# Router logits of the expert stage: swapped matmul operands, an ACT copy, a PE turn back, and a reordered DVE logit step

A Trainium2 kernel in raw Bass, reviewed for correctness before it was run.

## The reference

~~~python
import numpy as np
import jax
import jax.numpy as jnp
def _softmax(x, axis=-1):
    return jax.nn.softmax(x, axis=axis)
def _gelu(x):
    return jax.nn.gelu(x, approximate=True)
def _silu(x):
    return jax.nn.silu(x)
def _sigmoid(x):
    return jax.nn.sigmoid(x)
def _layernorm(x, axis=-1, eps=1e-05):
    m = jnp.mean(x, axis=axis, keepdims=True)
    v = jnp.var(x, axis=axis, keepdims=True)
    return (x - m) / jnp.sqrt(v + eps)
def _scatter_add(tgt, idx, src, axis=0):
    return tgt.at[idx].add(src)
def _segment_sum(src, seg, n):
    return jax.ops.segment_sum(src, seg, n)
kernel_name = 'mk_gnn_ffn_d1_gnn_r32_e99859'
def setup_inputs(seed: int=0):
    np.random.seed(seed)
    _w = jnp.asarray
    def _rec_inputs():
        import jax
        import jax.numpy as jnp
        _gk = jax.random.key(seed)
        x = -0.0002117 + 1 * jax.random.normal(jax.random.fold_in(_gk, 1), (10000, 512), jnp.float32)
        _s = jax.random.randint(jax.random.fold_in(_gk, 2), (5000,), 0, 10000, jnp.int32)
        _d = jax.random.randint(jax.random.fold_in(_gk, 3), (5000,), 0, 10000, jnp.int32)
        _loop = jnp.arange(10000, dtype=jnp.int32)
        src = jnp.concatenate([_s, _d, _loop])
        dst = jnp.concatenate([_d, _s, _loop])
        _o = jnp.argsort(dst, stable=True)
        src = src[_o]
        dst = dst[_o]
        return (x, src, dst)
    x, src, dst = _rec_inputs()
    def _L0_gnn_setup():
        import jax, jax.numpy as jnp
        import numpy as np
        N_NODES = 50000
        N_EDGES = 25000
        IN_C = 512
        HID_C = 512
        def _sage_layer(x, src, dst, Wl, bl, Wr, a):
            n = x.shape[0]
            msg = x[src]
            agg = jax.ops.segment_sum(msg, dst, num_segments=n)
            deg = jax.ops.segment_sum(jnp.ones((src.shape[0],), x.dtype), dst, num_segments=n)
            agg = agg / jnp.maximum(deg, 1.0)[:, None]
            out = agg @ Wl + bl + x @ Wr
            return jnp.where(out >= 0, out, a * out)
        key = jax.random.key(seed)
        ks = jax.random.split(key, 16)
        x = jax.random.normal(ks[0], (N_NODES, IN_C), dtype=jnp.float32)
        edge_index = jax.random.randint(ks[1], (2, N_EDGES), 0, N_NODES, dtype=jnp.int64)
        inp = {'x': x, 'edge_index': edge_index}
        dims = [(IN_C, HID_C), (HID_C, HID_C), (HID_C, HID_C)]
        for i, (ci, co) in enumerate(dims):
            s = 1.0 / np.sqrt(ci)
            inp[f'Wl{i}'] = jax.random.uniform(ks[2 + 4 * i], (ci, co), jnp.float32, -s, s)
            inp[f'bl{i}'] = jax.random.uniform(ks[3 + 4 * i], (co,), jnp.float32, -s, s)
            inp[f'Wr{i}'] = jax.random.uniform(ks[4 + 4 * i], (ci, co), jnp.float32, -s, s)
            inp[f'a{i}'] = jnp.full((co,), 0.25, dtype=jnp.float32)
        return inp
    _L0_gnn_all = _L0_gnn_setup()
    _L0_gnn_in = {k: v for k, v in _L0_gnn_all.items() if k in ('Wl0', 'bl0', 'Wr0', 'a0', 'Wl1', 'bl1', 'Wr1', 'a1', 'Wl2', 'bl2', 'Wr2', 'a2')}
    del _L0_gnn_all
    def _L0_ffn_setup():
        import jax, jax.numpy as jnp
        import numpy as np
        B, T, D, F, E, K = (8, 1024, 512, 64, 8, 2)
        def _moe_forward(x, Wr, br, W1, b1, W2, b2):
            Bx, Tx, Dx = x.shape
            xf = x.reshape(-1, Dx)
            logits = xf @ Wr + br
            probs = jax.nn.softmax(logits, axis=-1)
            vals, idx = jax.lax.top_k(probs, K)
            cw = (jax.nn.one_hot(idx, E, dtype=x.dtype) * vals[..., None]).sum(axis=1)
            def body(acc, params):
                W1e, b1e, W2e, b2e, cwe = params
                h = jax.nn.relu(xf @ W1e + b1e)
                y = h @ W2e + b2e
                return (acc + cwe[:, None] * y, None)
            out, _ = jax.lax.scan(body, jnp.zeros_like(xf), (W1, b1, W2, b2, cw.T))
            return out.reshape(Bx, Tx, Dx)
        key = jax.random.key(seed)
        k0, k1, k2, k3 = jax.random.split(key, 4)
        s_d = 1.0 / np.sqrt(D)
        s_f = 1.0 / np.sqrt(F)
        return {'x': jax.random.normal(k0, (B, T, D), jnp.float32), 'Wr': jax.random.uniform(k1, (D, E), jnp.float32, -s_d, s_d), 'br': jnp.zeros((E,), jnp.float32), 'W1': jax.random.uniform(k2, (E, D, F), jnp.float32, -s_d, s_d), 'b1': jnp.zeros((E, F), jnp.float32), 'W2': jax.random.uniform(k3, (E, F, D), jnp.float32, -s_f, s_f), 'b2': jnp.zeros((E, D), jnp.float32)}
    _L0_ffn_all = _L0_ffn_setup()
    _L0_ffn_in = {k: v for k, v in _L0_ffn_all.items() if k in ('Wr', 'br', 'W1', 'b1', 'W2', 'b2')}
    del _L0_ffn_all
    return {'x': x, 'src': src, 'dst': dst, 'L0_gnn_Wl0': _L0_gnn_in['Wl0'], 'L0_gnn_bl0': _L0_gnn_in['bl0'], 'L0_gnn_Wr0': _L0_gnn_in['Wr0'], 'L0_gnn_a0': _L0_gnn_in['a0'], 'L0_gnn_Wl1': _L0_gnn_in['Wl1'], 'L0_gnn_bl1': _L0_gnn_in['bl1'], 'L0_gnn_Wr1': _L0_gnn_in['Wr1'], 'L0_gnn_a1': _L0_gnn_in['a1'], 'L0_gnn_Wl2': _L0_gnn_in['Wl2'], 'L0_gnn_bl2': _L0_gnn_in['bl2'], 'L0_gnn_Wr2': _L0_gnn_in['Wr2'], 'L0_gnn_a2': _L0_gnn_in['a2'], 'L0_ffn_Wr': _L0_ffn_in['Wr'], 'L0_ffn_br': _L0_ffn_in['br'], 'L0_ffn_W1': _L0_ffn_in['W1'], 'L0_ffn_b1': _L0_ffn_in['b1'], 'L0_ffn_W2': _L0_ffn_in['W2'], 'L0_ffn_b2': _L0_ffn_in['b2']}
def reference(x, src, dst, L0_gnn_Wl0, L0_gnn_bl0, L0_gnn_Wr0, L0_gnn_a0, L0_gnn_Wl1, L0_gnn_bl1, L0_gnn_Wr1, L0_gnn_a1, L0_gnn_Wl2, L0_gnn_bl2, L0_gnn_Wr2, L0_gnn_a2, L0_ffn_Wr, L0_ffn_br, L0_ffn_W1, L0_ffn_b1, L0_ffn_W2, L0_ffn_b2):
    import jax
    import jax.numpy as jnp
    def _L0_gnn_ref(x, edge_index, Wl0, bl0, Wr0, a0, Wl1, bl1, Wr1, a1, Wl2, bl2, Wr2, a2):
        import jax, jax.numpy as jnp
        import numpy as np
        N_NODES = 50000
        N_EDGES = 25000
        IN_C = 512
        HID_C = 512
        def _sage_layer(x, src, dst, Wl, bl, Wr, a):
            n = x.shape[0]
            msg = x[src]
            agg = jax.ops.segment_sum(msg, dst, num_segments=n)
            deg = jax.ops.segment_sum(jnp.ones((src.shape[0],), x.dtype), dst, num_segments=n)
            agg = agg / jnp.maximum(deg, 1.0)[:, None]
            out = agg @ Wl + bl + x @ Wr
            return jnp.where(out >= 0, out, a * out)
        src, dst = (edge_index[0], edge_index[1])
        x = _sage_layer(x, src, dst, Wl0, bl0, Wr0, a0)
        x = _sage_layer(x, src, dst, Wl1, bl1, Wr1, a1)
        x = _sage_layer(x, src, dst, Wl2, bl2, Wr2, a2)
        return x
    def _L0_ffn_ref(x, Wr, br, W1, b1, W2, b2):
        import jax, jax.numpy as jnp
        import numpy as np
        B, T, D, F, E, K = (8, 1024, 512, 64, 8, 2)
        def _moe_forward(x, Wr, br, W1, b1, W2, b2):
            Bx, Tx, Dx = x.shape
            xf = x.reshape(-1, Dx)
            logits = xf @ Wr + br
            probs = jax.nn.softmax(logits, axis=-1)
            vals, idx = jax.lax.top_k(probs, K)
            cw = (jax.nn.one_hot(idx, E, dtype=x.dtype) * vals[..., None]).sum(axis=1)
            def body(acc, params):
                W1e, b1e, W2e, b2e, cwe = params
                h = jax.nn.relu(xf @ W1e + b1e)
                y = h @ W2e + b2e
                return (acc + cwe[:, None] * y, None)
            out, _ = jax.lax.scan(body, jnp.zeros_like(xf), (W1, b1, W2, b2, cw.T))
            return out.reshape(Bx, Tx, Dx)
        return _moe_forward(x, Wr, br, W1, b1, W2, b2)
    edge_index = jnp.stack([src, dst])
    x = x + _L0_gnn_ref(_layernorm(x, axis=-1), edge_index, L0_gnn_Wl0, L0_gnn_bl0, L0_gnn_Wr0, L0_gnn_a0, L0_gnn_Wl1, L0_gnn_bl1, L0_gnn_Wr1, L0_gnn_a1, L0_gnn_Wl2, L0_gnn_bl2, L0_gnn_Wr2, L0_gnn_a2)
    x = x + _L0_ffn_ref(_layernorm(x, axis=-1)[None], L0_ffn_Wr, L0_ffn_br, L0_ffn_W1, L0_ffn_b1, L0_ffn_W2, L0_ffn_b2)[0]
    return x
_drawn_inputs = setup_inputs
def setup_inputs(seed=0):
    import zlib
    import numpy as np
    out = dict(_drawn_inputs(seed))
    spreads = {'L0_gnn_a0': (0.25, 0.6),
     'L0_gnn_a1': (0.25, 0.6),
     'L0_gnn_a2': (0.25, 0.6),
     'L0_ffn_br': (0.0, 0.1),
     'L0_ffn_b1': (0.0, 0.635),
     'L0_ffn_b2': (0.0, 0.1)}
    factors = {'L0_gnn_bl0': 7.775, 'L0_gnn_bl1': 4.666, 'L0_gnn_bl2': 2.689}
    for name, (base, spread) in spreads.items():
        noise = np.random.default_rng([zlib.crc32(name.encode()), seed]).standard_normal(out[name].shape)
        drawn = base * np.exp(spread * noise) if base else spread * noise
        out[name] = jnp.asarray(drawn.astype(out[name].dtype))
    for name, factor in factors.items():
        out[name] = (out[name] * factor).astype(out[name].dtype)
    return out
~~~

## The kernel before

This version passed the check below.

Parts that the change does not touch are left out, as marked.

~~~python
from contextlib import ExitStack
import concourse.bass as bass
from concourse import mybir
ALU = mybir.AluOpType
ACT = mybir.ActivationFunctionType
AX = mybir.AxisListType
F32 = mybir.dt.float32
F32R = mybir.dt.float32r
BF16 = mybir.dt.bfloat16
I32 = mybir.dt.int32
U32 = mybir.dt.uint32
P = 128
EPS = 1e-5
FAR = 1 << 22
STEP = 2.0 ** 12
UNDER = 1.0 - 2.0 ** -13
FIRST, LATE = 3, 9
RING = 8
AWAY = 26
def at(i, c, ring):
    return i * ring + c, c % ring, i + c // ring
def build(nc, x, src, dst, Wl, bl, Wr, al, Wg, bg, W1, b1, W2, b2, out):
    N, D = x.shape
    E = src.shape[0]
    X = W1.shape[0]
    F = W1.shape[2]
    C = D // P
    LAYERS = len(Wl)
    NT = -(-N // P)
    ET = -(-E // P)
    ER = E - (ET - 1) * P
    NR = N - (NT - 1) * P
    PAIRS = NT // 2
    assert D == 512 and X * F == 512 and X == 8 and NT == 2 * PAIRS + 1 and ET == 4 * PAIRS + 1
    EB = ET - P
    ZERO = ET * P
    BLOCKS = [(0, P), (1, EB)]
    def uses(slot):
        return PAIRS + (slot == 0)
    y_d = nc.dram_tensor("y_rows", (NT * P, D), F32, kind="Internal").ap()
    s_d = nc.dram_tensor("sum_rows", (ET * P + 1, D), F32, kind="Internal").ap()
    z_d = nc.dram_tensor("z_rows", (AWAY * P, D), F32, kind="Internal").ap()
    b2_d = nc.dram_tensor("b2_rows", (4 * X, D), F32, kind="Internal").ap()
    with ExitStack() as ctx:
        def sb(name, shape, dt=F32):
            return ctx.enter_context(nc.sbuf_tensor(name, shape, dt))
        def pb(name, shape, dt=F32):
            return ctx.enter_context(nc.psum_tensor(name, shape, dt))
        def sem(name):
            return ctx.enter_context(nc.semaphore(name))
# ... lines 51 to 53 left out
        res = sb("res", [P, NT, D])
        wz_at = nc.sbuf_base
        wz = sb("wz", [P, C, D])
        rows_at = nc.sbuf_base
        rows = sb("rows", [P, RING, D])
        wy_at = rows_at + 16 * D
        outs_at = nc.sbuf_base
        outs = sb("outs", [P, 4, D])
# ... lines 62 to 67 left out
        acol = sb("acol", [P, 2, C])
        ident = sb("ident", [P, P])
        iota = sb("iota", [P, P])
        lists_at = nc.sbuf_base
# ... lines 72 to 76 left out
        wgs = sb("wgs", [P, C, X])
        bgs = sb("bgs", [P, X])
        st = sb("st", [P, 2, 17])
        sm = sb("sm", [P, 2, 8 * X])
        LG, EX, TOP, CW, HIGH, LOW = (X * k for k in (0, 1, 2, 3, 4, 6))
        STAT, MEAN, VAR, RSTD, SHIFT, LOWEST, SUM, INV, IDX, TOPW = 0, 6, 7, 8, 9, 10, 11, 12, 13, 15
        op = sb("op", [P, 2, 8])
        LO, HI, DST, START, HEAD, BEGUN, NEXT, PREV = range(8)
# ... lines 85 to 88 left out
        cwT = nc.alloc_sbuf_tensor_at("cwT", [P, 2, P], F32R, offset=lists_at)
        highs = nc.alloc_sbuf_tensor_at("highs", [P, 4, D], F32R, offset=hw_at)
        up_raw = nc.alloc_sbuf_tensor_at("up_raw", [P, C, D], F32, offset=res_at)
        up_high = nc.alloc_sbuf_tensor_at("up_high", [P, C, D], F32R, offset=res_at)
        up_low = nc.alloc_sbuf_tensor_at("up_low", [P, C, D], F32R, offset=res_at + 16 * D)
        up_cross = nc.alloc_sbuf_tensor_at("up_cross", [P, C, D], F32R, offset=res_at + 32 * D)
        wg2 = nc.alloc_sbuf_tensor_at("wg2", [P, C, 2 * X], F32R, offset=res_at + 48 * D)
        twos = nc.alloc_sbuf_tensor_at("twos", [P, P], F32R, offset=res_at + 48 * D + 4 * P)
        b1s = nc.alloc_sbuf_tensor_at("b1s", [P, D], F32R, offset=res_at + 52 * D)
        b1raw, b1high = res[:, 24, :], res[:, 25, :]
        two_rows = res[:, 12, 2 * P:2 * P + 1]
        down_raw = nc.alloc_sbuf_tensor_at("down_raw", [P, C, D], F32, offset=res_at + 56 * D)
        down_high = nc.alloc_sbuf_tensor_at("down_high", [P, C, D], F32R, offset=res_at + 56 * D)
        down_low = nc.alloc_sbuf_tensor_at("down_low", [P, C, D], F32R, offset=res_at + 72 * D)
        down_cross = nc.alloc_sbuf_tensor_at("down_cross", [P, C, D], F32R, offset=res_at + 88 * D)
        h_high = nc.alloc_sbuf_tensor_at("h_high", [P, D], F32R, offset=wz_at)
        h_low = nc.alloc_sbuf_tensor_at("h_low", [P, D], F32R, offset=wz_at + 4 * D)
        h_cross = nc.alloc_sbuf_tensor_at("h_cross", [P, D], F32R, offset=wz_at + 8 * D)
        xhs = nc.alloc_sbuf_tensor_at("xhs", [P, 2, D], F32R, offset=wy_at)
        xls = nc.alloc_sbuf_tensor_at("xls", [P, 2, D], F32R, offset=wy_at + 8 * D)
        xcs = nc.alloc_sbuf_tensor_at("xcs", [P, 2, D], F32R, offset=hw_at)
        b2s = nc.alloc_sbuf_tensor_at("b2s", [P, D], F32R, offset=hw_at + 8 * D)
        avec = nc.alloc_sbuf_tensor_at("avec", [P, D], F32, offset=hw_at + 12 * D)
        wy = nc.alloc_sbuf_tensor_at("wy", [P, C, D], F32, offset=wy_at)
        w_high = nc.alloc_sbuf_tensor_at("w_high", [P, C, D], F32R, offset=wy_at)
        w_low = nc.alloc_sbuf_tensor_at("w_low", [P, C, D], F32R, offset=wz_at)
        w_part = nc.alloc_sbuf_tensor_at("w_part", [P, C, D], F32R, offset=outs_at)
        w_cross = nc.alloc_sbuf_tensor_at("w_cross", [P, C, D], F32R, offset=hw_at)
        x_high = nc.alloc_sbuf_tensor_at("x_high", [P, D], F32R, offset=hTs_at)
        x_low = nc.alloc_sbuf_tensor_at("x_low", [P, D], F32R, offset=bvec_at)
        x_cross = nc.alloc_sbuf_tensor_at("x_cross", [P, 2, D], F32R, offset=outs_at + 8 * D)
        lows = nc.alloc_sbuf_tensor_at("lows", [P, RING, D], F32R, offset=rows_at)
        sel = nc.alloc_sbuf_tensor_at("sel", [P, 4, P], F32R, offset=hTs_at)
        lower, ones, first = (hTs[:, 0, k, :] for k in range(3))
        onehot = hTs1.bitcast(BF16).rearrange("p (g n) -> p g n", g=4)
        mendM = hTs1[:, 0:2 * ET].rearrange("p (b t) -> p b t", b=2)
        openlo = [hTs1[:, 320:320 + P], outs[:, 3, 320:320 + P]]
# ... lines 126 to 146 left out
        psH = pb("psH", [P, D])
        psM = pb("psM", [P, D])
        def psZ(l, s):
            return (psY[s] if l == 0 else (psH, psM)[s])[:, :]
        ids_pad = sem("ids_pad")
        ids_in = sem("ids_in")
# ... lines 153 to 213 left out
        mend_st = sem("mend_st")
        lg_ps = sems("lg_ps", 2)
        lg_sb = sems("lg_sb", 2)
        p_sb = sems("p_sb", 2)
# ... lines 218 to 220 left out
        cw_sb = sems("cw_sb", 2)
        hT_ps = sems("hT_ps", 2)
        o_ps = sems("o_ps", 2)
        o_sb = sems("o_sb", 2)
        o_st = sems("o_st", 2)
        z_st = sem("z_st")
        z_back = sem("z_back")
        ex_in = sem("ex_in")
        ex_set = sem("ex_set")
        hid_high = sem("hid_high")
        hid_low = sem("hid_low")
        hid_cross = sem("hid_cross")
        down_ps = sem("down_ps")
        down_wide = sem("down_wide")
        top_set = sem("top_set")
        gchain = sem("gchain")
        cw_made = sem("cw_made")
        pad_set = sem("pad_set")
        block = ctx.enter_context(nc.Block())
        def all_turns(eng, signals, rounds, step=1):
            for slot, s in enumerate(signals):
                eng.wait_ge(s, rounds * uses(slot) * step)
        def turns(eng, n, fresh):
            if fresh:
                yield 0
            with eng.Fori(1 if fresh else 0, n) as i:
                yield i
        def each_pair(eng, step, fresh):
            for i in turns(eng, PAIRS, fresh):
                for c in range(2):
                    step(i, c)
            step(PAIRS, 0)
        def span(eng, first, last):
            if eng is nc.tensor:
                yield from range(first, last)
            else:
                with eng.Fori(first, last) as i:
                    yield i
        def each_split(eng, step):
            for c in range(2):
                step(0, c)
            for i in span(eng, 1, PAIRS - 1):
                for c in range(2):
                    step(i, c)
            for t in range(NT - 3, NT):
                step(t // 2, t % 2)
        def each_four(eng, step, fresh):
            for i in turns(eng, PAIRS, fresh):
                for c in range(4):
                    step(i, c)
            step(PAIRS, 0)
        def landed(t, l):
            slot = t % RING
# ... lines 274 to 283 left out
        START_SLOT = (1, 0)
        MEND_SLOT = (2, 3)
# ... lines 286 to 407 left out
        def _(pool):
# ... lines 409 to 412 left out
            pool.iota(iota[:, :], pattern=[[1, P]], base=0, channel_multiplier=0,
                      allow_small_or_imprecise_dtypes=True).then_inc(const_set, 1)
            pool.memset(ident[:, :], 0.0).then_inc(const_set, 1)
            pool.memset(hTs0[:, 0:2 * P], 1.0).then_inc(const_set, 1)
            pool.memset(hTs0[:, 2 * P:3 * P], 0.0).then_inc(const_set, 1)
# ... lines 418 to 456 left out
            for l in range(LAYERS):
# ... lines 458 to 476 left out
                for b, r in BLOCKS:
                    pool.wait_ge(mend_add, 2 * l + b + 1)
                    pool.indirect_dma_start(out=s_d, out_offset=bass.IndirectOffsetOnAxis(
                                                ap=ixf[0:r, 2 + b:3 + b], axis=0),
                                            in_=rows[0:r, MEND_SLOT[b], :], in_offset=None,
                                            bounds_check=ZERO, oob_is_err=False).then_inc(mend_st, 16)
                if l + 1 == LAYERS:
                    pool.memset(cwT[:, :, :].bitcast(F32), 0.0).then_inc(pad_set, 1)
# ... lines 485 to 501 left out
            def gates(k):
                s, n = k % 2, k // 2
                def gate(a):
                    return sm[:, s, a:a + X]
                pool.wait_ge(top_set, k + 1)
# ... lines 507 to 511 left out
                pool.wait_ge(gchain, 2 * (k + 1))
                pool.tensor_tensor(gate(CW), gate(LG), gate(EX), ALU.add).then_inc(cw_made, 1)
            gather_own(0, xn_ready, LAYERS)
            gather_own(1, xn_ready, LAYERS)
# ... lines 516 to 526 left out
        def _(pe):
            def transposes(dest, tile, signal=None):
                for c in range(C):
                    mm = pe.transpose(dest[:, c * P:(c + 1) * P], tile[:, c * P:(c + 1) * P], ident[:, :])
                if signal is not None:
                    mm.then_inc(signal, 1)
            def turn_lists():
                pe.wait_ge(rows_set, 1)
                for b, r in BLOCKS:
                    for k, name in enumerate(("src", "lo", "hi", "head")):
                        mm = pe.transpose(psS[b][:, k * P:k * P + r], flt_rows(name, b)[0:r, :], ident[0:r, 0:r])
                    mm.then_inc(lists_ps, 1)
            def x_transpose(i, c, k):
                t, s, n = at(i, c, 2)
# ... lines 541 to 543 left out
            def kept_product(dest, t, w, signal):
                for c in range(C):
                    mm = pe.matmul(dest, part(t, c), w[:, c, :], start=(c == 0), stop=(c == C - 1))
                mm.then_inc(signal, 1)
            def y_product(i, c, k):
                t, s, n = at(i, c, 2)
# ... lines 550 to 552 left out
            def y_high(i, c, k):
# ... lines 554 to 556 left out
                for q in range(C):
                    mm = pe.matmul(psY[s][:, :], x_high[:, q * P:(q + 1) * P], w_high[:, q, :],
                                   start=(q == 0), stop=False, skip_group_check=True)
                mm.then_inc(hh_ps, 1)
            def y_low(i, c, k):
                t, s, n = at(i, c, 2)
                pe.wait_ge(xl_set, (k - 1) * NT + t + 1)
                for q in range(C):
                    mm = pe.matmul(psY[s][:, :], x_low[:, q * P:(q + 1) * P], w_low[:, q, :],
                                   start=False, stop=(q == C - 1), skip_group_check=True)
                mm.then_inc(ll_ps, 1)
            def y_cross(i, c, k):
                t, s, n = at(i, c, 2)
                pe.wait_ge(xd_set[s], (k - 1) * uses(s) + n + 1)
                pe.wait_ge(wide[s], (k - 1) * uses(s) + n + 1)
                for q in range(C):
                    mm = pe.matmul(psY[s][:, :], x_cross[:, s, q * P:(q + 1) * P], w_cross[:, q, :],
                                   start=False, stop=(q == C - 1), skip_group_check=True)
                mm.then_inc(y_ps[s], 1)
            def count(i, c, start=False):
                t, g, n = at(i, c, 4)
                pe.wait_ge(oh_set[g], 2 * (n + 1))
# ... lines 579 to 615 left out
            def plan_counts():
# ... lines 617 to 620 left out
                for b, r in BLOCKS:
                    mm = pe.transpose(psH[:, (1 + b) * P:(1 + b) * P + r], openlo[b][0:r, :], ident[0:r, 0:r])
                mm.then_inc(plan_ps, 1)
            def plan_heads():
                pe.wait_ge(plan_rp, 1)
                for b, r in BLOCKS:
                    mm = pe.matmul(psS[b][0:r, 0:NT], openlo[b][:, 0:r], starts, start=True, stop=True)
                mm.then_inc(plan_hf, 1)
            def z_product(i, c, l):
                t, s, n = at(i, c, 2)
                pe.wait_ge(z_sb[s], l * uses(s) + n)
                kept_product(psZ(l, s), t, wz, z_ps[s])
            def first_z(l):
                pe.wait_ge(z_sb[0], l * uses(0))
                for q in range(C):
                    pe.wait_ge(wz_row[q], 16 * l)
                    mm = pe.matmul(psZ(l, 0), part(0, q), wz[:, q, :], start=(q == 0), stop=(q == C - 1))
                mm.then_inc(z_ps[0], 1)
            def z_half(i, c, l, half):
                t, s, n = at(i, c, 2)
# ... lines 641 to 644 left out
                if half == 1:
                    mm.then_inc(z_ps[s], 1)
            def segment_sum(i, c, l):
                t, g, n = at(i, c, 4)
# ... lines 649 to 653 left out
                pe.wait_ge(lo_set[g], used + 1)
                pe.matmul(psS[g % 2][:, :], sel[:, g, :], highs[:, g, :], start=True, stop=False)
                pe.matmul(psS[g % 2][:, :], sel[:, g, :], lows[:, t % RING, :], start=False, stop=True)\
                  .then_inc(seg_ps[g], 1)
            pe.wait_ge(const_set, 10)
            for l in range(LAYERS):
# ... lines 660 to 688 left out
                for b, r in BLOCKS:
                    for kb, kr in BLOCKS[b:]:
                        pe.wait_ge(mend_in[kb], 16 * (l + 1))
                        mm = pe.matmul(psS[b][0:r, :], mendM[0:kr, kb, b * P:b * P + r],
                                       rows[0:kr, START_SLOT[kb], :], start=(kb == b), stop=(kb == 1))
                    mm.then_inc(mend_ps, 1)
                for node in late[2:-2]:
                    z_product(*node, l)
                if l + 1 < LAYERS:
                    x_transpose(0, 0, l + 1)
                    x_transpose(0, 1, l + 1)
                for node in late[-2:]:
                    z_product(*node, l)
            def x_turn(k):
                s, n = k % 2, k // 2
                pe.wait_ge(xn_ready[s], LAYERS * uses(s) + n + 1)
                pe.wait_ge(xd_set[s], (LAYERS - 1) * uses(s) + n)
                transposes(psT[s], rows[:, 2 + s, :], xT_ps[s])
            def router(k):
                s, n = k % 2, k // 2
                pe.wait_ge(xh_set, (LAYERS - 1) * NT + k + 1)
                pe.wait_ge(xl_set, (LAYERS - 1) * NT + k + 1)
                if k > 0:
                    pe.wait_ge(lg_sb[1 - s], (k - 1) // 2 + 1)
                for q in range(C):
                    pe.matmul(psM[:, 0:2 * X], xhs[:, s, q * P:(q + 1) * P], wg2[:, q, :], start=(q == 0), stop=False)
                for q in range(C):
                    mm = pe.matmul(psM[:, 0:2 * X], xls[:, s, q * P:(q + 1) * P], wg2[:, q, :], start=False,
                                   stop=(q == C - 1))
                mm.then_inc(lg_ps[s], 1)
            def up_parts(k):
                s, n = k % 2, k // 2
                pe.wait_ge(hg_sb[s], n)
                for q in range(C):
                    pe.matmul(psY[s][:, :], xhs[:, s, q * P:(q + 1) * P], up_high[:, q, :],
                              start=(q == 0), stop=False, skip_group_check=True)
                for q in range(C):
                    mm = pe.matmul(psY[s][:, :], xls[:, s, q * P:(q + 1) * P], up_low[:, q, :],
                                   start=False, stop=(q == C - 1), skip_group_check=True)
                mm.then_inc(ll_ps, 1)
            def up_across(k):
                s, n = k % 2, k // 2
                pe.wait_ge(xd_set[s], (LAYERS - 1) * uses(s) + n + 1)
                pe.wait_ge(wide[s], (LAYERS - 1) * uses(s) + n + 1)
                for q in range(C):
                    mm = pe.matmul(psY[s][:, :], xcs[:, s, q * P:(q + 1) * P], up_cross[:, q, :],
                                   start=False, stop=False, skip_group_check=True)
                pe.matmul(psY[s][:, :], twos[:, :], b1s[:, :], start=False, stop=True, skip_group_check=True)\
                  .then_inc(y_ps[s], 1)
            def hidden_turn(k):
# ... lines 739 to 744 left out
                pe.wait_ge(cw_set[s], n + 1)
                pe.transpose(psS[1][0:4 * X, 0:P], sm[:, s, HIGH:HIGH + 4 * X], ident[:, :])\
                  .then_inc(cw_ps[s], 1)
            def down_parts(k):
# ... lines 749 to 752 left out
                for q in range(C):
                    pe.matmul(psH[:, :], h_high[:, q * P:(q + 1) * P], down_high[:, q, :],
                              start=(q == 0), stop=False, skip_group_check=True)
                pe.wait_ge(hid_low, k + 1)
                for q in range(C):
                    mm = pe.matmul(psH[:, :], h_low[:, q * P:(q + 1) * P], down_low[:, q, :],
                                   start=False, stop=(q == C - 1), skip_group_check=True)
                mm.then_inc(down_ps, 1)
            def down_across(k):
                s, n = k % 2, k // 2
                pe.wait_ge(hid_cross, k + 1)
                pe.wait_ge(down_wide, k + 1)
                for q in range(C):
                    pe.matmul(psH[:, :], h_cross[:, q * P:(q + 1) * P], down_cross[:, q, :],
                              start=False, stop=False, skip_group_check=True)
                pe.wait_ge(cw_sb[s], n + 1)
                pe.matmul(psH[:, :], cwT[:, s, :], b2s[:, :], start=False, stop=True, skip_group_check=True)\
                  .then_inc(o_ps[s], 1)
            x_turn(0)
            all_turns(pe, z_sb, LAYERS)
            pe.wait_ge(ex_set, 2 * C + 3)
            for k in range(NT):
                router(k)
                up_parts(k)
                if k + 1 < NT:
                    x_turn(k + 1)
                if k == 2:
                    pe.wait_ge(b2_back, 16)
                if k >= 2:
                    down_parts(k - 2)
                up_across(k)
                if k >= 1:
                    hidden_turn(k - 1)
                if k >= 2:
                    down_across(k - 2)
            down_parts(NT - 2)
            hidden_turn(NT - 1)
            down_across(NT - 2)
            down_parts(NT - 1)
            down_across(NT - 1)
        @block.scalar
        def _(act):
            def copy(o, i_, signal):
                act.activation(o, i_, ACT.Copy).then_inc(signal, 1)
            def keep_xT(i, c, k):
                t, s, n = at(i, c, 2)
                act.wait_ge(xT_ps[s], k * uses(s) + n + 1)
                if k == 0:
                    copy(kept(t), psT[s][:, :], xT_kept[s])
                    return
                act.activation(psS[s][:, :], psT[s][:, :], ACT.Relu, scale=-1.0).then_inc(neg_ps[s], 1)
                act.wait_ge(neg_ps[s], (k - 1) * uses(s) + n + 1)
                for q in range(C):
                    x_ = act.activation(part(t, q), psS[s][:, q * P:(q + 1) * P], ACT.Copy,
                                        scale=acol[:, k - 1, q:q + 1])
                x_.then_inc(neg_set[s], 1)
            def widen(i, c, k):
                t, s, n = at(i, c, 2)
                act.wait_ge(ll_ps, (k - 1) * NT + t + 1)
                act.activation(psY[s][:, :], psY[s][:, :], ACT.Copy, scale=1.0 + 1.0 / STEP).then_inc(wide[s], 1)
            def take_y(i, c, k):
                t, s, n = at(i, c, 2)
# ... lines 815 to 865 left out
                    act.wait_ge(b2_st, 16)
                all_turns(act, y_ps, l + 1)
                all_turns(act, y_st, l + 1, 16)
                high(0, 0, l)
                high(0, 1, l)
                for nodes, edges in sum_blocks():
                    ahead = two_on(edges)
                    for k, e in enumerate(edges):
                        for a in ahead[k:k + 1]:
                            high(*a, l)
                        take_sums(*e, l)
                    for e in edges:
                        store_sums(*e, l)
            def x_top(k):
                s, n = k % 2, k // 2
                act.wait_ge(xT_ps[s], LAYERS * uses(s) + n + 1)
                act.wait_ge(y_ps[s], LAYERS * uses(s) + n)
                act.activation(xhs[:, s, :], psT[s][:, :], ACT.Copy, scale=UNDER).then_inc(xh_set, 1)
            def exps(k):
                s, n = k % 2, k // 2
                act.wait_ge(lg_sb[s], n + 1)
                act.activation(sm[:, s, EX:EX + X], sm[:, s, LG:LG + X], ACT.Exp, scale=-1.0,
                               bias=st[:, s, LOWEST:LOWEST + 1], accum_out=st[:, s, SUM:SUM + 1])\
                   .then_inc(p_sb[s], 1)
            def up_wide(k):
                s, n = k % 2, k // 2
                act.wait_ge(ll_ps, (LAYERS - 1) * NT + k + 1)
                act.activation(psY[s][:, :], psY[s][:, :], ACT.Copy, scale=1.0 + 1.0 / STEP).then_inc(wide[s], 1)
            def gated(k):
                s, n = k % 2, k // 2
                act.wait_ge(y_ps[s], LAYERS * uses(s) + n + 1)
                act.wait_ge(cw_made, k + 1)
                act.wait_ge(hT_ps[s], n)
                for e in range(X):
                    cols = slice(e * F, (e + 1) * F)
                    g_ = act.activation(outs[:, 2 + s, cols], psY[s][:, cols], ACT.Relu,
                                        scale=sm[:, s, CW + e:CW + e + 1])
                g_.then_inc(hg_sb[s], 1)
            def norm(k):
                s, n = k % 2, k // 2
                act.wait_ge(shift_in[s], n + 1)
                act.activation(rows[:, 2 + s, :], kept(place(k)), ACT.Identity, scale=st[:, s, RSTD:RSTD + 1],
                               bias=st[:, s, SHIFT:SHIFT + 1]).then_inc(xn_ready[s], 1)
            def h_top(k):
                s, n = k % 2, k // 2
                act.wait_ge(down_ps, k)
                act.wait_ge(hT_ps[s], n + 1)
                act.activation(h_high[:, :], psS[0][:, :], ACT.Copy, scale=UNDER).then_inc(hid_high, 1)
                act.wait_ge(o_ps[s], n)
                act.wait_ge(cw_ps[s], n + 1)
                copy(cwT[0:4 * X, s, :], psS[1][0:4 * X, 0:P], cw_sb[s])
            def widen_down(k):
                act.wait_ge(down_ps, k + 1)
                act.activation(psH[:, :], psH[:, :], ACT.Copy, scale=1.0 + 1.0 / STEP).then_inc(down_wide, 1)
            act.wait_ge(mend_add, 2 * LAYERS)
            act.wait_ge(pad_set, 2)
            norm(0)
            x_top(0)
            for k in range(NT):
                if k >= 2:
                    h_top(k - 2)
                if k + 1 < NT:
                    norm(k + 1)
                if k >= 1:
                    gated(k - 1)
                exps(k)
                up_wide(k)
                if k + 1 < NT:
                    x_top(k + 1)
                if k >= 2:
                    widen_down(k - 2)
            h_top(NT - 2)
            gated(NT - 1)
            widen_down(NT - 2)
            h_top(NT - 1)
            widen_down(NT - 1)
        @block.vector
        def _(dve):
            done = [0]
            def link(ins):
# ... lines 946 to 1002 left out
            def split_b2():
# ... lines 1004 to 1009 left out
                link(dve.tensor_scalar(b2raw, b2raw, is_low, None, ALU.mult))
                dve.scalar_tensor_tensor(b2s[0:4 * X, :], b2high, is_high, b2raw, ALU.mult, ALU.add).then_inc(b2_set, 1)
            def carry(k):
                dve.memset(scrap[:, k:k + 1], 0.0)
# ... lines 1014 to 1019 left out
            def variance(s):
                var = st[:, s, VAR:VAR + 1]
                dve.tensor_scalar(var, var, EPS, None, ALU.add).then_inc(var_in[s], 1)
            def norm_x(i, c, one=None):
                t, s, n = at(i, c, 2)
                dve.wait_ge(x_in[s], 16 * (n + 1))
                moments(s, rows[:, s, :], one or linker(t, 2))
            def norm_x_end(i, c):
# ... lines 1028 to 1030 left out
                dve.tensor_scalar(rows[:, 2 + s, :], rows[:, s, :], st[:, s, MEAN:MEAN + 1],
                                  st[:, s, RSTD:RSTD + 1], ALU.subtract, ALU.mult).then_inc(xn_ready[s], 1)
            def one_hot(i, c):
                t, g, n = at(i, c, 4)
# ... lines 1035 to 1108 left out
            def take_z(i, c, l):
                t, s, n = at(i, c, 2)
                dve.wait_ge(z_ps[s], l * uses(s) + n + 1)
                dve.tensor_tensor(kept(t), psZ(l, s), bvec[:, :], ALU.add).then_inc(z_sb[s], 1)
            def select(i, c, l):
                t, g, n = at(i, c, 4)
# ... lines 1115 to 1128 left out
            def bend(i, c, k):
                t, s, n = at(i, c, 2)
                dve.wait_ge(neg_set[s], (k - 1) * uses(s) + n + 1)
                dve.scalar_tensor_tensor(kept(t), psT[s][:, :], 0.0, kept(t), ALU.max, ALU.add).then_inc(xT_kept[s], 1)
            def high_x(i, c, k):
                t, s, n = at(i, c, 2)
# ... lines 1135 to 1137 left out
            def split_x(i, c, k):
# ... lines 1139 to 1149 left out
                dve.wait_ge(xd_set[so], (k - 1) * uses(so) + no + 1)
                dve.tensor_tensor(x_low[:, :], kept(t), x_high[:, :].bitcast(F32), ALU.subtract).then_inc(xl_set, 1)
                dve.wait_ge(xl_set, used + 1)
                dve.wait_ge(y_ps[s], k * uses(s) + n)
# ... lines 1154 to 1179 left out
            def split_small():
# ... lines 1181 to 1189 left out
                link(dve.tensor_scalar(b1raw, b1raw, ident[:, 1:2], None, ALU.mult))
                link(dve.scalar_tensor_tensor(b1s[:, :], b1high, ident[:, 0:1], b1raw, ALU.mult, ALU.add))
                dve.sem_inc(ex_set, 1)
            def split_half(raw, high_, low_, cross_, q, again):
                if not again:
                    link(dve.tensor_scalar(cross_[:, q, :], raw[:, q, :], UNDER, None, ALU.mult))
                    link(dve.tensor_tensor(low_[:, q, :], raw[:, q, :], row(cross_, q), ALU.subtract))
                else:
                    link(dve.tensor_tensor(high_[:, q, :], raw[:, q, :], row(low_, q), ALU.subtract))
                    link(dve.scalar_tensor_tensor(cross_[:, q, :], row(cross_, q), -1.0 / STEP, row(low_, q),
                                                  ALU.mult, ALU.add))
                    link(dve.tensor_scalar(low_[:, q, :], row(low_, q), STEP, None, ALU.mult))
                    dve.sem_inc(ex_set, 1)
# ... lines 1203 to 1209 left out
            def x_parts(k):
                s, n = k % 2, k // 2
                dve.wait_ge(y_ps[s], LAYERS * uses(s) + n)
                dve.wait_ge(xh_set, (LAYERS - 1) * NT + k + 1)
                dve.tensor_tensor(xls[:, s, :], psT[s][:, :], xhs[:, s, :].bitcast(F32), ALU.subtract)\
                   .then_inc(xl_set, 1)
                dve.wait_ge(xl_set, (LAYERS - 1) * NT + k + 1)
                dve.scalar_tensor_tensor(xcs[:, s, :], xls[:, s, :].bitcast(F32), -(1.0 + STEP), psT[s][:, :],
                                         ALU.mult, ALU.add).then_inc(xd_set[s], 1)
            def h_parts(k):
                s, n = k % 2, k // 2
                dve.wait_ge(hid_high, k + 1)
                dve.tensor_tensor(h_low[:, :], psS[0][:, :], h_high[:, :].bitcast(F32), ALU.subtract).then_inc(hid_low, 1)
                dve.wait_ge(hid_low, k + 1)
                dve.wait_ge(o_ps[1 - s], (k + 1) // 2)
                dve.scalar_tensor_tensor(h_cross[:, :], h_low[:, :].bitcast(F32), -(1.0 + STEP), psS[0][:, :],
                                         ALU.mult, ALU.add).then_inc(hid_cross, 1)
            def gate_parts(k):
                s, n = k % 2, k // 2
                high, low = (sm[:, s, a:a + 2 * X].rearrange("p (g e) -> p g e", g=2) for a in (HIGH, LOW))
                twice = sm[:, s, CW:CW + X].unsqueeze(1).to_broadcast([P, 2, X])
                dve.wait_ge(cw_made, k + 1)
                dve.wait_ge(cw_ps[s], n)
                link(dve.tensor_copy(high.bitcast(F32R), twice))
                dve.tensor_tensor(low, twice, high, ALU.subtract).then_inc(cw_set[s], 1)
            def experts(k, ahead=True, own=True):
                s, n, na = k % 2, k // 2, k // 2 + 1
                if ahead:
                    degree, own_x = col(rdeg, node_of(k + 2)), kept(place(k + 2))
                a, v, q = rows[:, s, :], rows[:, 2 + s, :], outs[:, s, :]
                def stat(k, size=1):
                    return st[:, s, k:k + size]
                def gate(k, size=X):
                    return sm[:, s, k:k + size]
                if own:
                    dve.wait_ge(lg_ps[s], n + 1)
                    k_lg = step(dve.scalar_tensor_tensor(gate(LG), psM[:, 0:X], -1.0, bgs[:, :],
                                                         ALU.mult, ALU.subtract))
                    after(k_lg)
                    k_lg = step(dve.tensor_tensor(gate(LG), gate(LG), psM[:, X:2 * X], ALU.subtract))
                if ahead:
                    if k + 2 == NT - AWAY:
                        dve.wait_ge(z_back, 16 * (AWAY // 2))
                    dve.wait_ge(node_in[s], 16 * ((LAYERS - 1) * uses(s) + na + 1))
                    k_a = step(dve.scalar_tensor_tensor(a, a, degree, own_x, ALU.mult, ALU.add))
                if own:
                    after(k_lg)
                    dve.tensor_reduce(stat(LOWEST), gate(LG), AX.X, ALU.min).then_inc(lg_sb[s], 1)
                if ahead:
                    after(k_a)
                    dve.wait_ge(xT_ps[s], LAYERS * uses(s) + na)
                    step(dve.scalar_tensor_tensor(v, a, 0.0, avec[:, :], ALU.min, ALU.mult))
                    dve.wait_ge(xe_in[s], 16 * (na + 1))
                    k_q = step(dve.scalar_tensor_tensor(q, a, 0.0, q, ALU.max, ALU.add))
                if own:
                    dve.wait_ge(p_sb[s], n + 1)
                    step(dve.reciprocal(stat(INV), stat(SUM)))
                    carry(0)
                    k_top = step(dve.max(gate(TOP), gate(EX)))
                if ahead:
                    after(k_q)
                    k_x = step(dve.tensor_tensor(own_x, q, v, ALU.add))
                if own:
                    after(k_top)
                    step(dve.tensor_scalar(stat(TOPW, 2), sm[:, s, TOP:TOP + 2], stat(INV), None, ALU.mult))
                    carry(1)
                    k_idx = step(dve.max_index(smi[:, :], gate(TOP), gate(EX)))
                if ahead:
                    after(k_x)
                    carry(2)
                    k_bn = step(dve.bn_stats(stat(STAT, 6), own_x))
                if own:
                    after(k_idx)
                    dve.tensor_copy(stat(IDX, 2), smi[:, 0:2]).then_inc(top_set, 1)
                if ahead:
                    after(k_bn)
                    carry(3)
                    k_var = step(dve.bn_aggr(stat(MEAN, 2), stat(STAT, 6)))
                if ahead:
                    after(k_var)
                    variance(s)
            def finish(k):
                s, n = k % 2, k // 2
                dve.wait_ge(o_ps[s], n + 1)
                dve.tensor_tensor(kept(place(k)), psH[:, :], kept(place(k)), ALU.add).then_inc(o_sb[s], 1)
            def step(ins):
                done[0] += 1
                ins.then_inc(vchain, 1)
                return done[0]
            def after(k):
                dve.wait_ge(vchain, k)
            for l in range(LAYERS):
# ... lines 1302 to 1373 left out
_INS = ["x", "src", "dst"] + [f"L0_gnn_{k}{l}" for l in range(3) for k in ("Wl", "bl", "Wr", "a")] \
    + [f"L0_ffn_{k}" for k in ("Wr", "br", "W1", "b1", "W2", "b2")]
def kernel(**inputs):
# ... lines 1377 to 1382 left out
    for name in _INS:
        a = _np.ascontiguousarray(inputs[name])
        arrays[f"in_{name}"] = a
        aps[name] = nc.dram_tensor(f"in_{name}", a.shape, _mybir.dt.from_np(a.dtype), kind="ExternalInput").ap()
    out = nc.dram_tensor("out_rows", inputs["x"].shape, F32, kind="ExternalOutput").ap()
# ... lines 1388 to 1393 left out
~~~

## The change

The router product is turned round so that the small gate matrix `wg2` is the stationary operand and the high and low halves of x stream past it together as one 256-column moving operand. This replaces eight short matmuls per node tile with four long ones. ScalarE copies the 16 × 256 result, negated, to SBUF, and two PE transposes bring it back to one token per partition. VectorE then adds the four partial products with a single reduce over an access pattern and subtracts the bias. The neighbour sum of the tile two ahead moves in front of the logit wait, so VectorE has work during the extra hop.

~~~diff
--- before.py
+++ after.py
@@ -103,8 +103,10 @@
         down_cross = nc.alloc_sbuf_tensor_at("down_cross", [P, C, D], F32R, offset=res_at + 88 * D)
         h_high = nc.alloc_sbuf_tensor_at("h_high", [P, D], F32R, offset=wz_at)
         h_low = nc.alloc_sbuf_tensor_at("h_low", [P, D], F32R, offset=wz_at + 4 * D)
         h_cross = nc.alloc_sbuf_tensor_at("h_cross", [P, D], F32R, offset=wz_at + 8 * D)
+        x_both = nc.alloc_sbuf_tensor_at("x_both", [P, 2, 2, D], F32R, offset=wy_at)
+        logitT = nc.alloc_sbuf_tensor_at("logitT", [P, 2 * P], F32, offset=wz_at + 12 * D)
         xhs = nc.alloc_sbuf_tensor_at("xhs", [P, 2, D], F32R, offset=wy_at)
         xls = nc.alloc_sbuf_tensor_at("xls", [P, 2, D], F32R, offset=wy_at + 8 * D)
         xcs = nc.alloc_sbuf_tensor_at("xcs", [P, 2, D], F32R, offset=hw_at)
         b2s = nc.alloc_sbuf_tensor_at("b2s", [P, D], F32R, offset=hw_at + 8 * D)
@@ -235,8 +237,10 @@
         top_set = sem("top_set")
         gchain = sem("gchain")
         cw_made = sem("cw_made")
         pad_set = sem("pad_set")
+        router_ps = sem("router_ps")
+        logit_set = sem("logit_set")
         block = ctx.enter_context(nc.Block())
         def all_turns(eng, signals, rounds, step=1):
             for slot, s in enumerate(signals):
                 eng.wait_ge(s, rounds * uses(slot) * step)
@@ -704,18 +708,23 @@
                 pe.wait_ge(xn_ready[s], LAYERS * uses(s) + n + 1)
                 pe.wait_ge(xd_set[s], (LAYERS - 1) * uses(s) + n)
                 transposes(psT[s], rows[:, 2 + s, :], xT_ps[s])
             def router(k):
-                s, n = k % 2, k // 2
+                s = k % 2
                 pe.wait_ge(xh_set, (LAYERS - 1) * NT + k + 1)
                 pe.wait_ge(xl_set, (LAYERS - 1) * NT + k + 1)
+                pe.wait_ge(logit_set, k)
+                for q in range(C):
+                    mm = pe.matmul(psM[0:2 * X, 0:2 * P], wg2[:, q, :], x_both[:, :, s, q * P:(q + 1) * P],
+                                   start=(q == 0), stop=(q == C - 1))
+                mm.then_inc(router_ps, 1)
+            def router_turn(k):
+                s = k % 2
+                pe.wait_ge(logit_set, k + 1)
                 if k > 0:
                     pe.wait_ge(lg_sb[1 - s], (k - 1) // 2 + 1)
-                for q in range(C):
-                    pe.matmul(psM[:, 0:2 * X], xhs[:, s, q * P:(q + 1) * P], wg2[:, q, :], start=(q == 0), stop=False)
-                for q in range(C):
-                    mm = pe.matmul(psM[:, 0:2 * X], xls[:, s, q * P:(q + 1) * P], wg2[:, q, :], start=False,
-                                   stop=(q == C - 1))
+                for j in range(2):
+                    mm = pe.transpose(psM[:, (2 + j) * P:(3 + j) * P], logitT[:, j * P:(j + 1) * P], ident[:, :])
                 mm.then_inc(lg_ps[s], 1)
             def up_parts(k):
                 s, n = k % 2, k // 2
                 pe.wait_ge(hg_sb[s], n)
@@ -773,8 +782,9 @@
             pe.wait_ge(ex_set, 2 * C + 3)
             for k in range(NT):
                 router(k)
                 up_parts(k)
+                router_turn(k)
                 if k + 1 < NT:
                     x_turn(k + 1)
                 if k == 2:
                     pe.wait_ge(b2_back, 16)
@@ -880,8 +890,14 @@
                 s, n = k % 2, k // 2
                 act.wait_ge(xT_ps[s], LAYERS * uses(s) + n + 1)
                 act.wait_ge(y_ps[s], LAYERS * uses(s) + n)
                 act.activation(xhs[:, s, :], psT[s][:, :], ACT.Copy, scale=UNDER).then_inc(xh_set, 1)
+            def take_logits(k):
+                s, n = k % 2, k // 2
+                act.wait_ge(router_ps, k + 1)
+                if k > 0:
+                    act.wait_ge(lg_ps[1 - s], (k - 1) // 2 + 1)
+                act.activation(logitT[0:2 * X, :], psM[0:2 * X, 0:2 * P], ACT.Copy, scale=-1.0).then_inc(logit_set, 1)
             def exps(k):
                 s, n = k % 2, k // 2
                 act.wait_ge(lg_sb[s], n + 1)
                 act.activation(sm[:, s, EX:EX + X], sm[:, s, LG:LG + X], ACT.Exp, scale=-1.0,
@@ -923,8 +939,9 @@
             x_top(0)
             for k in range(NT):
                 if k >= 2:
                     h_top(k - 2)
+                take_logits(k)
                 if k + 1 < NT:
                     norm(k + 1)
                 if k >= 1:
                     gated(k - 1)
@@ -1240,20 +1257,19 @@
                 def stat(k, size=1):
                     return st[:, s, k:k + size]
                 def gate(k, size=X):
                     return sm[:, s, k:k + size]
-                if own:
-                    dve.wait_ge(lg_ps[s], n + 1)
-                    k_lg = step(dve.scalar_tensor_tensor(gate(LG), psM[:, 0:X], -1.0, bgs[:, :],
-                                                         ALU.mult, ALU.subtract))
-                    after(k_lg)
-                    k_lg = step(dve.tensor_tensor(gate(LG), gate(LG), psM[:, X:2 * X], ALU.subtract))
                 if ahead:
                     if k + 2 == NT - AWAY:
                         dve.wait_ge(z_back, 16 * (AWAY // 2))
                     dve.wait_ge(node_in[s], 16 * ((LAYERS - 1) * uses(s) + na + 1))
                     k_a = step(dve.scalar_tensor_tensor(a, a, degree, own_x, ALU.mult, ALU.add))
                 if own:
+                    dve.wait_ge(lg_ps[s], n + 1)
+                    parts = psM[:, 2 * P:4 * P].rearrange("p (h r) -> p h r", h=2)[:, :, 0:2 * X]
+                    k_lg = step(dve.tensor_reduce(gate(LG), parts.rearrange("p h (g e) -> p e h g", g=2), AX.XY, ALU.add))
+                    after(k_lg)
+                    k_lg = step(dve.tensor_tensor(gate(LG), gate(LG), bgs[:, :], ALU.subtract))
                     after(k_lg)
                     dve.tensor_reduce(stat(LOWEST), gate(LG), AX.X, ALU.min).then_inc(lg_sb[s], 1)
                 if ahead:
                     after(k_a)
~~~

## The check

The check is the build for the chip, then a run in the instruction-level simulator with its race detector on. The run must end, and the outputs must be finite and agree with the reference within bounds. The ways it can end:

A. it passes
B. a data race: two accesses to the same memory (SBUF, PSUM or DRAM) that nothing orders, a PSUM bank conflict among them
C. a semaphore race: a wait that different increments can meet, or an increment or clear that is not ordered with a wait and can change what the wait sees
D. deadlock or hang: instructions wait on each other for ever, whether the build finds the cycle, the simulator stops, or the run times out
E. NaN or inf turns up in an output or on the way
F. wrong values: finite, but they differ from the reference by more than the check allows
G. a read of memory that was never written or still holds another tile's data, or an access out of bounds
H. the build refuses the kernel: no space, an operand or instruction that the hardware rules do not allow, or a check of the builder such as low-precision accumulation
I. the chip stops the program with an error

## The review, before the run

**PSUM bank psM (most risk).** PE, ACT and DVE now share one 2 KiB bank: the product in `psM[0:2 * X, 0:2 * P]`, the turned logits in columns 256 to 511. The Trainium skill's PSUM page says accesses by different engines to one bank and quadrant collide even at disjoint columns. Each pair therefore needs an order.
- PE product(k) to ACT read(k): `act.wait_ge(router_ps, k + 1)`.
- ACT read(k) to PE turn(k): `pe.wait_ge(logit_set, k + 1)`. `up_parts(k)`, which runs between them, writes psY.
- PE turn(k) to DVE read(k): `lg_ps[s]`, one increment per trip, waited at n + 1.
- DVE read(k-1) to PE product(k): this is the doubtful pair, because the `lg_sb` wait moved out of `router` into `router_turn`. `router(k)` still waits for `xh_set` at k + 1, which `x_top(k)` raises. On ACT, `x_top(k)` follows `exps(k-1)`, and that waits for `lg_sb` of k-1. DVE raises `lg_sb` only after the psM reduce, through `after(k_lg)`. The order holds transitively.
- DVE read(k-1) to ACT read(k): follows through `router_ps`.
- First trip: `all_turns(pe, z_sb, LAYERS)` ends the z use of psM.

**logitT.** It covers bytes wz_at + 12D to 14D. `h_high`, `h_low` and `h_cross` end at 12D, so none of these overlap it. The last-layer z products that read wz precede `router(0)` on PE, and ACT's first write waits for `router_ps`. Rewriting it at k waits for `lg_ps[1 - s]` at (k-1)//2 + 1, which is the turn of k-1.

Only partitions 0 to 15 are written, yet the transpose reads all 128. The rest holds finite last-layer weights, not unwritten memory. They land in output columns 16 to 127 of each half, which `[:, :, 0:2 * X]` leaves out. They add nothing elsewhere.

**x_both.** The shape [P, 2, 2, D] at wy_at puts half 0 on `xhs` and half 1, 8D bytes later, on `xls`. Both are waited for. Reuse by tile k+2 waits for `y_ps` of tile k, which PE raises after `router(k)`.

**Deadlock.** `lg_ps(k)` now also needs `take_logits(k)`, which sits behind `h_top(k-2)`. That waits for `hidden_turn(k-2)`, `down_parts(k-3)` and `down_across(k-4)`, all in PE trips before k. `up_parts(k)` needs `gated(k-2)`, from ACT trip k-1. `x_turn(k+1)` comes after the turn, and nothing the turn needs depends on it. On DVE, the `node_in` and `lg_ps` waits swap with only `vchain` raised between them, and both already stood before `lg_sb`.

**Counts.** `router_ps` and `logit_set` each rise once per k from one engine. No semaphore is cleared.

**Layout and sign.** Row g·8 + e, column h·128 + t holds weight part g, expert e, x part h and token t. After the turn, "p h (g e) -> p e h g" reduced over XY sums the four parts per expert. Negated logits minus `bgs` equals the old −logits − bias. `LG` keeps its meaning for `exps` and the gates.

**Numerics.** The same four high/low products are summed in another fp32 order. fp32 transposes are already used for x.

**Accumulation.** Four matmuls form one closed group in psM. Each transpose then overwrites its own columns, so no open sum is lost.

**Build.** 256 output columns fit one bank, M is 16 at partition 0, and the DVE reduce has one PSUM input with three free dimensions. Two more semaphores are needed; the total is not fully visible.

**Least trust.** The matmul takes a three-dimensional moving operand through a float32r alias that no instruction writes by that name, against a two-dimensional output. A strict builder check on shapes or float32r producers would object. `cwT`, cleared through an F32 bitcast yet read as float32r, suggests only that the producer rule lets such a memset pass. A hidden alias of wz row 3 is the other unknown.

A 82%, B 4%, C 1%, D 2%, E 1%, F 4%, G 1%, H 4%, I 1%

Forecast: A.

## The result

The version read memory that it had not written, or went out of bounds.

~~~text
RuntimeError: Attempt to read data for sbuf tensor x_both_65 (id: 41) accessed memory that's potentially conflicting with
  - xhs_67 (line 109, 
~~~

## The repair

A later version passed the same check. Against the failing version:

~~~diff
--- before.py
+++ after.py
@@ -100,20 +100,20 @@
         down_raw = nc.alloc_sbuf_tensor_at("down_raw", [P, C, D], F32, offset=res_at + 56 * D)
         down_high = nc.alloc_sbuf_tensor_at("down_high", [P, C, D], F32R, offset=res_at + 56 * D)
         down_low = nc.alloc_sbuf_tensor_at("down_low", [P, C, D], F32R, offset=res_at + 72 * D)
         down_cross = nc.alloc_sbuf_tensor_at("down_cross", [P, C, D], F32R, offset=res_at + 88 * D)
         h_high = nc.alloc_sbuf_tensor_at("h_high", [P, D], F32R, offset=wz_at)
         h_low = nc.alloc_sbuf_tensor_at("h_low", [P, D], F32R, offset=wz_at + 4 * D)
         h_cross = nc.alloc_sbuf_tensor_at("h_cross", [P, D], F32R, offset=wz_at + 8 * D)
         x_both = nc.alloc_sbuf_tensor_at("x_both", [P, 2, 2, D], F32R, offset=wy_at)
         logitT = nc.alloc_sbuf_tensor_at("logitT", [P, 2 * P], F32, offset=wz_at + 12 * D)
-        xhs = nc.alloc_sbuf_tensor_at("xhs", [P, 2, D], F32R, offset=wy_at)
-        xls = nc.alloc_sbuf_tensor_at("xls", [P, 2, D], F32R, offset=wy_at + 8 * D)
+        xhs = x_both[:, 0]
+        xls = x_both[:, 1]
         xcs = nc.alloc_sbuf_tensor_at("xcs", [P, 2, D], F32R, offset=hw_at)
         b2s = nc.alloc_sbuf_tensor_at("b2s", [P, D], F32R, offset=hw_at + 8 * D)
         avec = nc.alloc_sbuf_tensor_at("avec", [P, D], F32, offset=hw_at + 12 * D)
         wy = nc.alloc_sbuf_tensor_at("wy", [P, C, D], F32, offset=wy_at)
         w_high = nc.alloc_sbuf_tensor_at("w_high", [P, C, D], F32R, offset=wy_at)
         w_low = nc.alloc_sbuf_tensor_at("w_low", [P, C, D], F32R, offset=wz_at)
         w_part = nc.alloc_sbuf_tensor_at("w_part", [P, C, D], F32R, offset=outs_at)
         w_cross = nc.alloc_sbuf_tensor_at("w_cross", [P, C, D], F32R, offset=hw_at)
         x_high = nc.alloc_sbuf_tensor_at("x_high", [P, D], F32R, offset=hTs_at)
~~~

## Why

**The fault.** The change adds a second tensor over the same bytes:

`x_both = nc.alloc_sbuf_tensor_at("x_both", [P, 2, 2, D], F32R, offset=wy_at)`

The old handles stay where they were: `xhs` at `wy_at` and `xls` at `wy_at + 8 * D`. One half of `x_both` is 2 × D × 4 = 8D bytes per partition. So half 0 lies exactly on `xhs` and half 1 exactly on `xls`.

All writers still use the old names. ScalarE writes `xhs[:, s, :]` in `x_top`, and VectorE writes `xls[:, s, :]` in `x_parts`. `x_both` is a new name, so the change shows every use of it. The only use is the moving operand in `router`, `x_both[:, :, s, q * P:(q + 1) * P]`. Nothing writes through `x_both`.

The simulator tracks which tensor the bytes belong to. When `router` reads through `x_both`, the bytes belong to `xhs`, and the read is refused: "Attempt to read data for sbuf tensor x_both_65 (id: 41) accessed memory that's potentially conflicting with - xhs_67 (line 109, ". Counted from the first hunk's header, line 109 of the changed file is the allocation of `xhs`. Since no write through `x_both` exists, the first matmul of `router(0)` should already meet the refusal. The printed part of the message does not name the instruction, so that is inferred.

Several older aliases follow another pattern. `h_high`, `h_low`, `h_cross`, `xcs` and `xhs` are each written under the name by which they are later read. `x_both` breaks it.

**The repair.** `xhs = x_both[:, 0]` and `xls = x_both[:, 1]` replace the two allocations by views of the one tensor. The writes of `x_top` and `x_parts` now count as writes of `x_both`. The read in `router` and the reads of `xhs` and `xls` in `up_parts` all go to that same tensor.

Both lines are needed, since `router` reads both halves in one operand. The other lines in the hunk are context.

**Cure or silence.** Addresses, instructions and semaphore waits are the same before and after, by the arithmetic above. The repair therefore does not change which bytes are moved or when. It corrects the declared ownership, so that the checker can see that producer and consumer share a tensor. It does not turn the check off. That this version passes, with no other line changed, also shows that the operand order, the three-dimensional moving operand, the psM sharing and the sign were sound as far as the check tests them.

**Not settled.** The message is cut off, so whether `xls` was listed too is not shown. Nor is it shown why the transposes of `logitT[:, j * P:(j + 1) * P]` are accepted. They read 128 partitions, while `take_logits` writes only `logitT[0:2 * X, :]`, and these lines stand unchanged in the version that passed. How finely the checker tracks ownership by partition is left open.

## On a chip

No harm from this alias would be expected on a chip; only the checker objects. By the Trainium skill's SBUF page an operand is a start address with steps and counts, so a tensor's name does not reach the hardware, and the code puts `x_both` on the very bytes of `xhs` and `xls`, with `router` waiting on `xh_set` and `xl_set`. No chip run is shown.

## The review in hindsight

The review saw the decisive fact and filed it under the wrong letter. Its paragraph on least trust names "a float32r alias that no instruction writes by that name", but from it expected only an objection by a "strict builder check on shapes or float32r producers". That put the doubt under H at 4% and left G at 1%.

The step that went wrong is the x_both paragraph: it "puts half 0 on `xhs` and half 1, 8D bytes later, on `xls`. Both are waited for." Address and order were proved, and it was assumed that this makes the read legal. Ownership was not asked about there. A search for writes of `x_both` in the change finds none, while `xhs` and `xls` remain separate allocations.

The comfort drawn from `cwT` was about the float32r producer rule and was no precedent for ownership. `cwT[:, :, :].bitcast(F32)` is a view of `cwT` itself, so that write counts for the tensor that is read. `x_both` and `xhs` are two allocations.

The work on psM, deadlock, counts, layout and sign held up, as the repaired version passed with all of it unchanged.

## What to carry to other kernels

When a change adds a second allocation at an offset already in use, list for each handle who writes and who reads it under that name. A read through a handle under which nothing was written, over bytes written under another handle, is what this simulator refused here, although addresses and semaphores were right. To read two neighbouring buffers as one operand, allocate one tensor and make the old names views of it. A dtype view of one tensor is not the same thing as a second tensor at the same offset.
